# A change to a kernel

A Trainium2 kernel in raw Bass. Each change is traced through the code before it is run; then its result is given, and at the end why.

## The kernel

This version passes the check below. Parts that the changes do not touch are left out, as marked.

~~~python
from contextlib import ExitStack
from math import pi
import concourse.bass as bass
from concourse import mybir
F32 = mybir.dt.float32
BF16 = mybir.dt.bfloat16
I32 = mybir.dt.int32
ALU = mybir.AluOpType
ACT = mybir.ActivationFunctionType
AX_X = mybir.AxisListType.X
P = 128
D = 128
FE = 32
J = 8
CH = P * J
HALF = CH // 2
W = 80
SLOTS = 7
# ... lines 19 to 21 left out
ROW = 1 + D
# ... lines 23 to 28 left out
def gnn_kernel(nc, x, src, dst, edge_attr, edge_weight, node_vec, time_w, time_b, Wx, bx, Wq, bq, Wk, bk,
# ... lines 30 to 51 left out
    with ExitStack() as whole:
        def sb(name, shape, dt=F32, ctx=whole):
            return ctx.enter_context(nc.sbuf_tensor(name, shape, dt))
        def sem(name, ctx=whole):
            return ctx.enter_context(nc.semaphore(name))
        def val(eng, v):
            return v if isinstance(v, int) else eng.snap(v)
        def again(eng, s, v):
            if not isinstance(v, int) or v > 0:
                eng.wait_ge(s, v)
        ident = sb("ident", [P, P])
        ones = sb("ones", [P, P])
        iota_row = sb("iota_row", [P, W])
# ... lines 65 to 76 left out
        early = whole.enter_context(ExitStack())
# ... lines 78 to 89 left out
        def pipelined(e, *stages):
            most = max(lag for lag, _ in stages)
# ... lines 92 to 105 left out
        layer0 = whole.enter_context(ExitStack())
# ... lines 107 to 111 left out
        with ExitStack() as ctx:
# ... lines 113 to 136 left out
            ps = [ctx.enter_context(nc.psum_tensor(f"psA{k}", [P, 512], F32)) for k in range(8)]
# ... lines 138 to 158 left out
            steps = ctx.enter_context(ExitStack())
            block = steps.enter_context(nc.Block())
# ... lines 161 to 163 left out
            def _(e):
# ... lines 165 to 190 left out
            def _(e):
# ... lines 192 to 194 left out
                e.memset(ones[:, :], 1.0).then_inc(consts, 1)
# ... lines 196 to 198 left out
                e.iota(iota_row[:, :], pattern=[[1, W]], base=0, channel_multiplier=0,
# ... lines 200 to 203 left out
            def _(e):
# ... lines 205 to 208 left out
                def turn_x(g, k):
# ... lines 210 to 216 left out
                    for b in range(GB):
                        mm = e.transpose(p_xT[k][:, b * P:(b + 1) * P], rows[:, b, :], ident[:, :])
                    mm.then_inc(xT_full, 1)
                def make_h(g, k):
# ... lines 221 to 227 left out
                    for b in range(GB):
                        mm = e.matmul(p_rows[k][:, b * D:(b + 1) * D], xT[k][:, b * P:(b + 1) * P], wxT[:, :], start=True, stop=True)
                    mm.then_inc(rows_full, 1)
# ... lines 231 to 236 left out
            def _(e):
# ... lines 238 to 272 left out
            def _(e):
                e.memset(eps_c[:, :], EPS)
                e.wait_ge(dst_in, 32)
                for k, op in enumerate((ALU.min, ALU.max)):
                    e.tensor_reduce(ends_a[:, k, :], dst_a[:, :, :], AX_X, op).then_inc(ends_done, 1)
                    e.tensor_reduce(ends_z[:, k:k + 1], dst_z[:, :], AX_X, op).then_inc(ends_done, 1)
                def copy_rows(g, k):
# ... lines 280 to 283 left out
                    e.tensor_tensor(h_rows[k][:, :, 1:ROW], p_rows[k][:, :].rearrange("p (b d) -> p b d", d=D),
                                    bx_b[:, :].unsqueeze(1).broadcast_to([P, GB, D]), ALU.add).then_inc(rows_done, 1)
# ... lines 286 to 293 left out
                e.scalar_tensor_tensor(out=aT[:, :], in0=ident[:, :], scalar=-GAMMA, in1=dT[:, :], op0=ALU.mult, op1=ALU.add)
                e.wait_ge(loads, LOADS)
                e.tensor_scalar(tw_b[:, :], tw_raw[:, :], 1.0 / (2.0 * pi), None, ALU.mult)
                e.tensor_scalar(tb_b[:, :], tb_raw[:, :], 1.0 / (2.0 * pi), 0.25, ALU.mult, ALU.add)
# ... lines 298 to 301 left out
                e.tensor_reduce(span_m[:, :], span_r[:, :], AX_X, ALU.max).then_inc(ends_done, 1)
# ... lines 303 to 307 left out
        def move_windows():
            with ExitStack() as ctx:
                block = ctx.enter_context(nc.Block())
                @block.vector
                def _(e):
                    e.tensor_scalar(start_b[:, :], start_b[:, :], float(W), float(N), ALU.add, ALU.min).then_inc(moved, 1)
# ... lines 314 to 319 left out
        def shift(c, k):
            return c[0] + (c[1] + k) // SLOTS, (c[1] + k) % SLOTS
        def number(c):
            return c[0] * SLOTS + c[1]
        def is_last(c):
            return isinstance(c[0], int) and number(c) == NCH - 1
        def is_first(c):
            return isinstance(c[0], int) and number(c) == 0
        def gathered(c, r):
            skipped = 16 * SKIP if c[1] == SLOTS - 1 else 0
            return c[0] * (16 * J) + r * (TURNS * 16 * J - skipped) + (16 * J - (skipped if is_last(c) else 0))
# ... lines 331 to 340 left out
        with ExitStack() as ctx:
# ... lines 342 to 370 left out
            p_turn = [ctx.enter_context(nc.psum_tensor(f"p_turn{k}", [P, 512], F32)) for k in range(4)]
            level, p_iota, p_tb = p_turn[3][:, 0:W], p_turn[3][:, W:2 * W], p_turn[3][:, 2 * W:2 * W + FE]
            p_score = [ctx.enter_context(nc.psum_tensor(f"p_score{k}", [P, J // 2, W], F32)) for k in range(2)]
            p_sum = ctx.enter_context(nc.psum_tensor("p_sum", [P, 2, W], F32))
            p_small = ctx.enter_context(nc.psum_tensor("p_small", [P, P + 2 * W], F32))
# ... lines 376 to 415 left out
            added = sem("added")
            cut_done = sem("cut_done")
            ready = sem("ready")
            fixed = sem("fixed0")
            READY = 3 * SLOTS + 3
            with ExitStack() as c2:
                block = c2.enter_context(nc.Block())
                @block.gpsimd
                def _(e):
# ... lines 425 to 429 left out
                def _(e):
                    e.memset(p_sum[:, :, :], 0.0).then_inc(ready, 1)
# ... lines 432 to 434 left out
            def layer0_round(r):
                at_first = isinstance(r, int)
                base = r * TURNS
                with ExitStack() as c2:
                    block = c2.enter_context(nc.Block())
# ... lines 440 to 444 left out
                    def _(e):
# ... lines 446 to 451 left out
                        def load_window(c):
                            u = c[1]
                            start = pick(e, number(c))
# ... lines 455 to 457 left out
                            e.dma_start(top_d[u][W:W + 1, :, :], qk_table[2 * FE:A2, 1, bass.ds(start, W)].unsqueeze(1).broadcast_to([1, 2, W])).then_inc(win_in[u], 16)
                        def load_src(c):
                            u = c[1]
                            at = LAST if is_last(c) else val(e, number(c) * CH)
                            by_p = "(j p) -> p j" if is_last(c) else "(p j) -> p j"
                            again(e, rows_in[u], val(e, gathered_before(c, r)))
                            e.sem_inc(passed, 1)
                            with nc.allow_non_contiguous_dma(reason="order of the last chunk's edges"):
                                e.dma_start(src_i[u][:, :], src[bass.ds(at, CH)].rearrange(by_p, j=J)).then_inc(src_in[u], 16)
                        def load_src_ahead(c):
                            i, u = c
                            if not (isinstance(i, int) and number(c) + AHEAD >= NCH):
                                load_src(shift(c, AHEAD))
                        def load_edges(c):
                            i, u = c
                            at = LAST if is_last(c) else val(e, number(c) * CH)
                            by_p = "(j p) -> p j" if is_last(c) else "(p j) -> p j"
                            again(e, sum_full, val(e, count(c) - SLOTS + 1))
                            e.sem_inc(passed, 1)
                            with nc.allow_non_contiguous_dma(reason="order of the last chunk's edges"):
                                e.dma_start(when[u][:, :], edge_weight[bass.ds(at, CH)].rearrange(by_p, j=J)).then_inc(loaded[u], 16)
                                e.dma_start(feat[u][:, :, :], edge_attr[bass.ds(at, CH), :].rearrange("(j p) f -> p j f" if is_last(c) else "(p j) f -> p j f", j=J)).then_inc(loaded[u], 16)
# ... lines 480 to 503 left out
                    def _(e):
                        def gather(c):
# ... lines 506 to 510 left out
                            for j in range(SKIP if is_last(c) else 0, J):
# ... lines 512 to 516 left out
                    def _(e):
                        def turn(c):
# ... lines 519 to 523 left out
                            for k in range(J // 2):
                                mm = e.transpose(p_turn[2][:, k * P:(k + 1) * P], rest[u][:, k, 0:2 * FE, :].rearrange("p f q -> p (f q)"), ident[:, :])
                            mm.then_inc(turn_full[2], 1)
                            for h in range(2):
                                again(e, turn_done[h], n0)
                                for k in range(4):
                                    mm = e.transpose(p_turn[h][:, k * P:(k + 1) * P], he[u][:, 4 * h + k, 1:ROW], ident[:, :])
                                mm.then_inc(turn_full[h], 1)
                        def scores(c):
# ... lines 533 to 537 left out
                            for h in range(2):
                                e.wait_ge(turn_done[h], n1)
                                again(e, masked[h], n0)
                                for k in (0, 2):
                                    pair = (4 * h + k) // 2
                                    e.matmul(p_score[h][:, k:k + 2, :], heT2[:, pair * P:(pair + 1) * P], qk_two[u][:, :, :], start=True, stop=False)
                                    for j in (4 * h + k, 4 * h + k + 1):
                                        mm = e.matmul(p_score[h][:, j % 4, :], heT1[:, j * P:(j + 1) * P], qk_win[u][:, :], start=False, stop=(j % 2 == 1))
                                mm.then_inc(score_full[h], 1)
# ... lines 547 to 551 left out
                        def spread_top(c):
                            e.wait_ge(top_d_done, val(e, count(c) + 1))
                            e.matmul(p_tops, ones[0:W + 1, :], top_d[c[1]][:, :, :], start=True, stop=True).then_inc(top_full, 1)
                        def sums(c):
# ... lines 556 to 559 left out
                            again(e, added, val(e, n))
                            for j in range(J):
                                e.matmul(p_sum[:, 0, :], he[u][:, j, 1:ROW], prob[:, j, :], start=(j == 0), stop=(j == J - 1))
                            for j in range(J):
                                mm = e.matmul(p_sum[0:A2, 1, :], rest[u][:, j // 2, :, j % 2], prob[:, j, :], start=(j == 0), stop=(j == J - 1))
                            mm.then_inc(sum_full, 1)
                        def step(c):
                            turn_top(c)
                            spread_top(c)
                            if not is_last(c):
                                scores(shift(c, 1))
                                if not is_last(shift(c, 1)):
                                    turn(shift(c, 2))
                            if not is_first(c):
                                sums(shift(c, -1))
# ... lines 575 to 596 left out
                    def _(e):
                        def times(c):
# ... lines 599 to 602 left out
                            part = rest[u][:, :, FE:2 * FE, :]
                            e.activation(part, part, ACT.Sin, scale=-2.0 * pi).then_inc(he_done, 1)
# ... lines 605 to 613 left out
                        def exps(c):
# ... lines 615 to 617 left out
                            start = pick(e, number(c))
# ... lines 619 to 625 left out
                        def step(c):
                            if not is_last(c):
                                copy_turns(shift(c, 1))
                                if not is_last(shift(c, 1)):
                                    times(shift(c, 2))
# ... lines 631 to 649 left out
                    def _(e):
                        def phases(c):
# ... lines 652 to 660 left out
                            e.tensor_tensor(turns_w[:, :, :, :], dist[:, :].rearrange("p (k q) -> p k q", q=2).unsqueeze(2).broadcast_to([P, J // 2, FE, 2]),
                                            tw_b[:, :].unsqueeze(1).unsqueeze(3).broadcast_to([P, J // 2, FE, 2]), ALU.mult).then_inc(turns_w_done, 1)
                            e.wait_ge(turns_w_done, n1)
                            e.tensor_tensor(turns[:, :, :, :], turns_w[:, :, :, :], p_tb.unsqueeze(1).unsqueeze(3).broadcast_to([P, J // 2, FE, 2]),
                                            ALU.add).then_inc(turns_done, 1)
                            e.wait_ge(turns_done, n1)
                            e.tensor_scalar(turns_r[:, :, :, :], turns[:, :, :, :], ROUND, None, ALU.add).then_inc(turns_r_done, 1)
                            e.wait_ge(turns_r_done, n1)
                            e.scalar_tensor_tensor(out=rest[u][:, :, FE:2 * FE, :], in0=turns_r[:, :, :, :], scalar=-ROUND,
                                                   in1=turns[:, :, :, :], op0=ALU.add, op1=ALU.subtract).then_inc(phase_done, 1)
                        def places(c):
# ... lines 672 to 675 left out
                            if is_last(c):
# ... lines 677 to 680 left out
                            e.tensor_scalar(in_win[:, :], dst_c[u][:, :], start_b[:, bass.ds(number(c), 1)], None, ALU.subtract).then_inc(in_win_done, 1)
                        def others(c):
# ... lines 683 to 687 left out
                            e.tensor_tensor(other[:, :, :], in_win[:, :].unsqueeze(2).broadcast_to([P, J, W]),
                                            p_iota.unsqueeze(1).broadcast_to([P, J, W]), ALU.not_equal).then_inc(other_done, 1)
                        def masks(c):
# ... lines 691 to 694 left out
                            for h in range(2):
                                e.wait_ge(score_full[h], n1)
                                e.scalar_tensor_tensor(out=score[:, 4 * h:4 * h + 4, :], in0=other[:, 4 * h:4 * h + 4, :], scalar=NEVER,
                                                       in1=p_score[h][:, :, :], op0=ALU.mult, op1=ALU.add).then_inc(masked[h], 1)
                            for h in range(2):
                                e.wait_ge(masked[h], n1)
                            e.tensor_reduce(top_j[:, :], score[:, :, :].rearrange("p j w -> p w j"), AX_X, ALU.max).then_inc(top_j_done, 1)
                        def tops_of_nodes(c):
                            e.wait_ge(topT_full, val(e, count(c) + 1))
                            e.tensor_reduce(top_n[:, :], p_topT, AX_X, ALU.max).then_inc(top_n_done, 1)
# ... lines 705 to 708 left out
                        def pick_start(c):
                            if c[1] == 0 and not is_first(c):
                                starts["two before"] = pick(e, number(shift(c, -2)))
                                starts["before"] = pick(e, number(shift(c, -1)))
# ... lines 713 to 717 left out
                            starts["now"] = pick(e, number(c))
                        def belows(c):
# ... lines 720 to 731 left out
                            e.tensor_tensor(prob_of(c)[:, :, :], score[:, :, :], level.unsqueeze(1).broadcast_to([P, J, W]),
                                            ALU.subtract).then_inc(below_done, 1)
                        def fades(c, start):
                            n = count(c)
                            n0, n1 = val(e, n), val(e, n + 1)
                            here = acc[:, :, bass.ds(start, W)]
                            again(e, added, n0)
                            e.wait_ge(fade_done, n1)
                            e.tensor_tensor(here, here, fade[:, :].unsqueeze(1).broadcast_to([P, 2, W]), ALU.mult).then_inc(faded, 1)
                        def add(c, start):
                            n1 = val(e, count(c) + 1)
                            here = acc[:, :, bass.ds(start, W)]
                            e.wait_ge(faded, n1)
                            e.wait_ge(sum_full, n1)
                            e.tensor_tensor(here, here, p_sum[:, :, :], ALU.add).then_inc(added, 1)
                        def step(c):
                            if not is_last(c):
                                places(shift(c, 1))
                            tops_of_nodes(c)
                            if not is_last(c):
                                others(shift(c, 1))
                            pick_start(c)
                            diagonals(c)
                            if not is_last(c) and not is_last(shift(c, 1)):
                                phases(shift(c, 2))
                            if not is_first(c):
                                if not is_first(shift(c, -1)):
                                    add(shift(c, -2), starts["two before"])
                                fades(shift(c, -1), starts["before"])
                            belows(c)
                            if not is_last(c):
                                masks(shift(c, 1))
# ... lines 764 to 768 left out
                        if at_first:
                            pipelined(e, (1, copy_k1))
                            e.wait_ge(k2_done, NG)
                            e.tensor_copy(p_iota, iota_row[:, :]).then_inc(fixed, 1)
                            e.tensor_copy(p_tb, tb_b[:, :]).then_inc(fixed, 1)
                            e.wait_ge(fixed, 2)
# ... lines 775 to 780 left out
                        add((TURNS - 1, SLOTS - 2), starts["before"])
                        fades((TURNS - 1, SLOTS - 1), starts["now"])
                        add((TURNS - 1, SLOTS - 1), starts["now"])
            layer0_round(0)
            spread_out = nc.values_load(span_i[0:1, 0:1], min_val=0, max_val=N)
            with nc.If(spread_out >= W):
# ... lines 787 to 789 left out
                with ExitStack() as c2:
                    block = c2.enter_context(nc.Block())
                    @block.sync
                    def _(e):
                        e.dma_start(start_b[:, :], start_dram[0, :].partition_broadcast(P)).then_inc(back_in, 16)
                    @block.vector
                    def _(e):
                        e.wait_ge(back_in, 16)
                        e.tensor_copy(start_i[:, :], start_b[0:1, :])
        with ExitStack() as c2:
            block = c2.enter_context(nc.Block())
            @block.sync
            def _(e):
# ... lines 803 to 814 left out
        with ExitStack() as ctx:
            X = sb("X", [P, BLOCKS, D], ctx=ctx)
# ... lines 817 to 841 left out
            ps = [ctx.enter_context(nc.psum_tensor(f"psC{k}", [P, 512], F32)) for k in range(8)]
            p_val, p_anti, p_out, p_x1, p_p, p_r, p_w, _ = ps
# ... lines 844 to 856 left out
            block = ctx.enter_context(nc.Block())
            LOADS2 = 16 * 8
            @block.sync
            def _(e):
# ... lines 861 to 903 left out
            def _(e):
# ... lines 905 to 912 left out
                def keep(g, k):
# ... lines 914 to 916 left out
                    e.tensor_tensor(x1_rows[:, bass.ds(blk, GB), :], xn[k][:, :, :],
                                    bn2_h[:, :].unsqueeze(1).broadcast_to([P, GB, D]), ALU.add).then_inc(s["rows_kept"], 1)
# ... lines 919 to 926 left out
            def _(e):
# ... lines 928 to 935 left out
                def turn_out(g, k):
                    e.wait_ge(s["outT_done"], val(e, g + 1))
                    again(e, s["y_done"], val(e, g))
                    for b in range(GB):
                        mm = e.transpose(p_out[:, b * P:(b + 1) * P], outT[k][:, b * P:(b + 1) * P], ident[:, :])
                    mm.then_inc(s["out_full"], 1)
                def turn_x1(g, k):
                    e.wait_ge(s["xn_done"], val(e, g + 1))
                    again(e, s["x1T_done"], val(e, g))
                    for b in range(GB):
                        mm = e.transpose(p_x1[:, b * P:(b + 1) * P], xn[k][:, b, :], ident[:, :])
                    mm.then_inc(s["x1_full"], 1)
                def tables(g, k):
# ... lines 949 to 952 left out
                    for i, (p, full, done) in enumerate(((p_p, "p_full", "p_done"), (p_r, "r_full", "r_done"))):
                        again(e, s[done], n0)
                        for b in range(GB):
                            mm = e.matmul(p[:, b * D:(b + 1) * D], x1T_g[k][:, b * P:(b + 1) * P], we1[:, i, :], start=True, stop=True)
                        mm.then_inc(s[full], 1)
# ... lines 958 to 963 left out
            def _(e):
# ... lines 965 to 982 left out
                    again(e, s["kept"], val(e, g - 1))
                    again(e, s["r_full"], val(e, g - 1))
                    e.sem_inc(passed, 1)
                    e.activation(x1T_g[k][:, :], p_x1[:, :], ACT.Copy).then_inc(s["x1T_done"], 1)
                def copy_p(g, k):
                    e.wait_ge(s["p_full"], val(e, g + 1))
                    again(e, p_out_d[k], val(e, (g - k) * 8))
                    e.sem_inc(passed, 1)
                    e.activation(p_rows[k][:, :, :], p_p[:, :].rearrange("p (b d) -> p b d", d=D), ACT.Copy).then_inc(s["p_done"], 1)
                pipelined(e, (2, roots), (3, copy_x1), (0, update), (0, outs), (3, copy_p))
            @block.vector
            def _(e):
                def pres(g, k):
                    n0, n1 = val(e, g), val(e, g + 1)
                    e.wait_ge(rden_in[k], val(e, (g - k) * 8 + 16))
                    e.wait_ge(s["val_full"], n1)
                    e.tensor_tensor(mean_v[:, :], p_val[:, :], rden_b[k][:, :], ALU.mult).then_inc(s["mean_done"], 1)
                    e.wait_ge(s["mean_done"], n1)
                    e.wait_ge(s["anti_full"], n1)
                    again(e, s["upd_done"], n0)
                    e.tensor_tensor(pre[:, :], p_anti[:, :], mean_v[:, :], ALU.add).then_inc(s["pre_done"], 1)
                def add_update(g, k):
                    at = place(e, g, G)
                    n0, n1 = val(e, g), val(e, g + 1)
                    e.wait_ge(s["upd_done"], n1)
                    again(e, s["outT_done"], n0)
                    e.tensor_tensor(h2[:, :], hT[:, bass.ds(at, G)], upd[:, :], ALU.add).then_inc(s["h2_done"], 1)
                def moments(g, k):
                    blk = place(e, g, GB)
                    n0, n1 = val(e, g), val(e, g + 1)
                    if isinstance(g, int) and g == 0:
                        e.wait_ge(x_in, 48)
                        e.wait_ge(loads, LOADS2)
                    e.wait_ge(s["out_full"], n1)
                    again(e, s["xn_done"], val(e, g - 1))
                    e.tensor_tensor(y[k][:, :, :], X[:, bass.ds(blk, GB), :], p_out[:, :].rearrange("p (b d) -> p b d", d=D), ALU.add).then_inc(s["y_done"], 1)
                    e.wait_ge(s["y_done"], n1)
                    again(e, s["mv_done"], n0)
                    for b in range(GB):
                        op = e.bn_stats(stats[:, b, :], y[k][:, b, :])
                    op.then_inc(s["stats_done"], 1)
                    e.wait_ge(s["stats_done"], n1)
                    e.sem_inc(passed, 1)
                    for b in range(GB):
                        op = e.bn_aggr(mv[k][:, b, :], stats[:, b, :])
                    op.then_inc(s["mv_done"], 1)
                def normal(g, k):
                    n0, n1 = val(e, g), val(e, g + 1)
                    e.wait_ge(s["root_done"], n1)
                    again(e, s["xn_done"], n0)
                    e.reciprocal(rstd[:, :], std[k][:, :]).then_inc(s["rstd_done"], 1)
                    e.wait_ge(s["rstd_done"], n1)
                    again(e, s["kept"], val(e, g - 1))
                    again(e, s["x1_full"], val(e, g - 1))
                    for b in range(GB):
                        op = e.tensor_scalar(xn[k][:, b, :], y[k][:, b, :], mv[k][:, b, 0:1], rstd[:, b:b + 1], ALU.subtract, ALU.mult)
                    op.then_inc(s["xn_done"], 1)
                def copy_r(g, k):
                    e.wait_ge(s["r_full"], val(e, g + 1))
                    again(e, r_out_d[k], val(e, (g - k) * 8))
                    e.tensor_tensor(r_rows[k][:, :, :], p_r[:, :].rearrange("p (b d) -> p b d", d=D),
                                    be1_b[:, :].unsqueeze(1).broadcast_to([P, GB, D]), ALU.add).then_inc(s["r_done"], 1)
                e.wait_ge(den_io, 32)
                e.tensor_scalar(den_e[:, :], den[:, :], 1.0e-16, None, ALU.add).then_inc(s["den_done"], 1)
                e.wait_ge(s["den_done"], 1)
                e.reciprocal(rden[:, :], den_e[:, :]).then_inc(s["rden_done"], 1)
                pipelined(e, (0, pres), (1, moments), (2, normal), (0, add_update), (3, copy_r))
                e.wait_ge(w_full, 1)
                e.tensor_copy(we2T[:, :], p_w[:, 0:P]).then_inc(w_done, 1)
                e.wait_ge(w_full, 2)
                e.tensor_copy(we2n[:, :], p_w[:, P:2 * P])
                e.tensor_copy(be2n[:, :], p_w[0:1, 2 * P:3 * P])
        with ExitStack() as ctx:
            msg = [sb(f"msg{k}", [P, J, D], ctx=ctx) for k in range(SLOTS)]
            src_i = [sb(f"src1_{k}", [P, J], I32, ctx=ctx) for k in range(SLOTS)]
            dst_c = [sb(f"dst1_{k}", [P, J], I32, ctx=ctx) for k in range(SLOTS)]
            r_win = [sb(f"r_win{k}", [W, D], ctx=ctx) for k in range(SLOTS)]
            hot = [sb(f"hot{k}", [P, J, W], ctx=ctx) for k in range(SLOTS)]
            dst_row = [sb(f"dst_row{k}", [W, CH], I32, ctx=ctx) for k in range(SLOTS)]
            node_c = sb("node_c", [W, 1], ctx=ctx)
# ... lines 1063 to 1072 stand in the diff
            rows_in = [sem(f"rows1_in{k}") for k in range(SLOTS)]
            in_win_done = sem("in_win_done")
            hot_done = sem("hot_done")
            hotT_done = sem("hotT_done")
            counted = sem("counted1")
            edge_full = [sem(f"edge_full{h}") for h in range(2)]
            both_done = [sem(f"both_done{h}") for h in range(2)]
            relu_done = sem("relu_done")
            sum_full = sem("sum1_full")
            added = sem("added1")
            added2 = sem("added2")
            cut_done = sem("cut1_done")
            fixed = sem("fixed1")
            def layer1_round(r):
                at_first = isinstance(r, int)
                base = r * TURNS
                with ExitStack() as c2:
# ... lines 1090 to 1095 stand in the diff
                            u = c[1]
                            at = LAST if is_last(c) else val(e, number(c) * CH)
                            by_p = "(j p) -> p j" if is_last(c) else "(p j) -> p j"
                            again(e, rows_in[u], val(e, gathered_before(c, r)))
                            e.sem_inc(passed, 1)
                            with nc.allow_non_contiguous_dma(reason="order of the last chunk's edges"):
                                e.dma_start(src_i[u][:, :], src[bass.ds(at, CH)].rearrange(by_p, j=J)).then_inc(src_in[u], 16)
                        def load_src_ahead(c):
                            i, u = c
                            if not (isinstance(i, int) and number(c) + AHEAD >= NCH):
                                load_src(shift(c, AHEAD))
                        def load_window(c):
                            u = c[1]
                            at = LAST if is_last(c) else val(e, number(c) * CH)
                            by_p = "(j p) -> p j" if is_last(c) else "(p j) -> p j"
                            start = pick(e, number(c))
                            again(e, sum_full, val(e, count(c) - SLOTS + 1))
                            e.sem_inc(passed, 1)
                            with nc.allow_non_contiguous_dma(reason="order of the last chunk's edges"):
                                e.dma_start(dst_c[u][:, :], dst[bass.ds(at, CH)].rearrange(by_p, j=J)).then_inc(loaded[u], 16)
                            e.dma_start(dst_row[u][:, :], dst[bass.ds(at, CH)].partition_broadcast(W)).then_inc(loaded[u], 16)
                            e.dma_start(r_win[u][:, :], r_table[bass.ds(start, W), :]).then_inc(loaded[u], 16)
                        def load(c):
                            load_window(c)
                            load_src_ahead(c)
                        def load_apart(c):
                            load_window(c)
                            if c[1] + AHEAD >= SLOTS:
                                load_src_ahead(c)
                        for u in range(SLOTS):
                            load_src((0, u))
                        chunks(e, load, apart_first=load_apart)
                    @block.gpsimd
                    def _(e):
                        def gather(c):
                            u = c[1]
                            e.wait_ge(src_in[u], val(e, (c[0] + base) * 16 + 16))
                            e.sem_inc(passed, 1)
                            again(e, sum_full, val(e, count(c) - SLOTS + 1))
                            e.sem_inc(passed, 1)
                            for j in range(SKIP if is_last(c) else 0, J):
                                e.indirect_dma_start(
                                    out=msg[u][:, j, :], out_offset=None, in_=p_table[:, :],
                                    in_offset=bass.IndirectOffsetOnAxis(ap=src_i[u][:, j:j + 1], axis=0)).then_inc(rows_in[u], 16)
                        chunks(e, gather)
                    @block.tensor
                    def _(e):
# ... lines 1143 to 1152 stand in the diff
                        def sums(c):
                            u = c[1]
                            n = count(c)
                            n0, n1 = val(e, n), val(e, n + 1)
                            e.wait_ge(relu_done, n1)
                            e.wait_ge(hot_done, n1)
# ... lines 1159 to 1176 stand in the diff
                    def _(e):
                        def relus(c):
                            u = c[1]
                            e.wait_ge(both_done[1], val(e, count(c) + 1))
                            e.sem_inc(passed, 1)
                            e.activation(msg[u][:, :, :], msg[u][:, :, :], ACT.Relu).then_inc(relu_done, 1)
                        chunks(e, relus)
                    @block.vector
                    def _(e):
                        def hots(c):
                            i, u = c
                            n = count(c)
                            n0, n1 = val(e, n), val(e, n + 1)
                            e.wait_ge(loaded[u], val(e, (i + base) * 48 + 48))
                            again(e, hot_done, n0)
                            if is_last(c):
                                e.memset(dst_c[u][:, 0:DUP // P], -1).then_inc(cut_done, 1)
                                e.memset(dst_c[u][0:DUP % P, DUP // P:DUP // P + 1], -1).then_inc(cut_done, 1)
                                e.memset(dst_row[u][:, 0:DUP], -1).then_inc(cut_done, 1)
                                e.wait_ge(cut_done, val(e, r * 3 + 3))
                            e.tensor_scalar(in_win[:, :], dst_c[u][:, :], start_b[:, bass.ds(number(c), 1)], None, ALU.subtract).then_inc(in_win_done, 1)
# ... lines 1198 to 1206 stand in the diff
                            n1 = val(e, count(c) + 1)
                            e.wait_ge(rows_in[u], val(e, gathered(c, r)))
# ... lines 1209 to 1215 stand in the diff
                            start = pick(e, number(c))
                            again(e, added, n0)
# ... lines 1218 to 1231 stand in the diff
                        if at_first:
                            e.tensor_copy(p_iota[:, :], iota_row[:, :]).then_inc(fixed, 1)
                            e.tensor_tensor(node_sq[:, :], ident[0:W, 0:W], iota_row[0:W, :], ALU.mult).then_inc(fixed, 1)
                            e.wait_ge(fixed, 2)
# ... lines 1236 to 1241 stand in the diff
            spread_out = nc.values_load(span_i[0:1, 0:1], min_val=0, max_val=N)
            with nc.If(spread_out >= W):
                with nc.Fori(1, ROUNDS) as w:
                    move_windows()
                    layer1_round(w)
        with ExitStack() as ctx:
            hid = [sb(f"hid{k}", [P, G], ctx=ctx) for k in range(2)]
            y = [sb(f"y1_{k}", [P, GB, D], ctx=ctx) for k in range(2)]
            stats = sb("stats1", [P, GB, 6], ctx=ctx)
            mv = sb("mv_last", [P, GB, 2], ctx=ctx)
            std = sb("std_last", [P, GB], ctx=ctx)
            rstd = sb("rstd1", [P, GB], ctx=ctx)
            shift_n = sb("shift_n1", [P, GB], ctx=ctx)
            o_rows = [sb(f"o_rows{k}", [P, GB, D], ctx=ctx) for k in range(2)]
            ps = [ctx.enter_context(nc.psum_tensor(f"psE{k}", [P, 512], F32)) for k in range(4)]
            p_hid, p_mesh = ps[0:2], ps[2:4]
            names = "hid_full hid_done mesh_full y_done stats_done mv_done root_done rstd_done shift_done o_done".split()
            s = {n: sem(n + "1") for n in names}
            o_out = [sem(f"o_out{k}") for k in range(2)]
            block = ctx.enter_context(nc.Block())
            @block.sync
            def _(e):
                def store(g, k):
                    at = val(e, g * G)
                    e.wait_ge(s["o_done"], val(e, g + 1))
                    e.sem_inc(passed, 1)
                    if isinstance(g, int) and g == NG - 1:
                        e.dma_start(out[FULL * P:N, :], o_rows[k][0:REST, 0, :]).then_inc(o_out[k], 16)
                    else:
                        e.dma_start(out[bass.ds(at, G), :].rearrange("(b p) d -> p b d", p=P), o_rows[k][:, :, :]).then_inc(o_out[k], 16)
                pipelined(e, (2, store))
                e.wait_ge(o_out[0], 16 * (NG - NG // 2))
                e.wait_ge(o_out[1], 16 * (NG // 2))
            @block.tensor
            def _(e):
                def hidden(g, k):
                    at = place(e, g, G)
                    again(e, s["hid_done"], val(e, g - 1))
                    e.matmul(p_hid[k][:, :], wn1[:, 0, :], x1T[:, bass.ds(at, G)], start=True, stop=False)
                    e.matmul(p_hid[k][:, :], we2n[:, :], acc[:, 0, bass.ds(at, G)], start=False, stop=False)
                    e.matmul(p_hid[k][:, :], be2n[:, :], acc[0:1, 1, bass.ds(at, G)], start=False, stop=True).then_inc(s["hid_full"], 1)
                def mesh(g, k):
                    e.wait_ge(s["hid_done"], val(e, g + 1))
                    again(e, s["y_done"], val(e, g - 1))
                    for b in range(GB):
                        mm = e.matmul(p_mesh[k][:, b * D:(b + 1) * D], hid[k][:, b * P:(b + 1) * P], wn2[:, :], start=True, stop=True)
                    mm.then_inc(s["mesh_full"], 1)
                pipelined(e, (0, hidden), (1, mesh))
            @block.scalar
            def _(e):
                def relus(g, k):
                    again(e, s["mesh_full"], val(e, g - 1))
                    e.wait_ge(s["hid_full"], val(e, g + 1))
                    e.sem_inc(passed, 1)
                    e.activation(hid[k][:, :], p_hid[k][:, :], ACT.Relu, bias=bn1_c[:, 0:1]).then_inc(s["hid_done"], 1)
                def roots(g, k):
                    e.wait_ge(s["mv_done"], val(e, g + 1))
                    again(e, s["rstd_done"], val(e, g))
                    e.sem_inc(passed, 1)
                    e.activation(std[:, :], mv[:, :, 1:2].rearrange("p b o -> p (b o)"), ACT.Sqrt, bias=eps_c[:, 0:1]).then_inc(s["root_done"], 1)
                def normal(g, k):
                    e.wait_ge(s["shift_done"], val(e, g + 1))
                    again(e, o_out[k], val(e, (g - k) * 8))
                    e.sem_inc(passed, 1)
                    for b in range(GB):
                        op = e.activation(o_rows[k][:, b, :], y[k][:, b, :], ACT.Identity, bias=shift_n[:, b:b + 1], scale=rstd[:, b:b + 1])
                    op.then_inc(s["o_done"], 1)
                pipelined(e, (2, normal), (0, relus), (1, roots))
            @block.vector
            def _(e):
                def moments(g, k):
                    blk = place(e, g, GB)
                    n0, n1 = val(e, g), val(e, g + 1)
                    e.wait_ge(s["mesh_full"], n1)
                    again(e, s["o_done"], val(e, g - 1))
                    e.scalar_tensor_tensor(out=y[k][:, :, :], in0=x1_rows[:, bass.ds(blk, GB), :], scalar=2.0,
                                           in1=p_mesh[k][:, :].rearrange("p (b d) -> p b d", d=D), op0=ALU.mult, op1=ALU.add).then_inc(s["y_done"], 1)
                    e.wait_ge(s["y_done"], n1)
                    again(e, s["mv_done"], n0)
                    for b in range(GB):
# ... lines 1322 to 1360 left out
~~~

## The check

Each version is built for the chip and then run in the instruction-level simulator with its race detector on. The run must end, and the outputs must be finite and agree with the reference within bounds. A version can fail by a data race, a semaphore race, a deadlock, NaN or inf, wrong values, a read of memory that it has not written, or a refusal by the build. The simulator fills memory that was never written with NaN and refuses most reads of bytes that still belong to an earlier tile.

## Change 1, to the kernel above

~~~diff
--- before.py
+++ after.py
@@ -1063,10 +1063,10 @@
             node_sq = sb("node_sq", [W, W], ctx=ctx)
             in_win = sb("in_win1", [P, J], ctx=ctx)
             counts = sb("counts1", [1, W], ctx=ctx)
-            hotT = sb("hotT", [W, J, P], ctx=ctx)
-            p_edge = [ctx.enter_context(nc.psum_tensor(f"p_edge{k}", [P, 4, D], F32)) for k in range(2)]
-            p_sum = ctx.enter_context(nc.psum_tensor("p_sum1", [P, W], F32))
-            p_count = ctx.enter_context(nc.psum_tensor("p_count", [1, J // 2 * W], F32))
+            hotT_k = [sb(f"hotT{k}", [W, J, P], ctx=ctx) for k in range(3)]
+            p_edge_k = [[ctx.enter_context(nc.psum_tensor(f"p_edge{k}_{h}", [P, 4, D], F32)) for h in range(2)] for k in range(3)]
+            p_bank = ctx.enter_context(nc.psum_tensor("p_bank1", [P, (1 + J // 2) * W], F32))
+            p_sum, p_count = p_bank[:, 0:W], p_bank[0:1, W:(1 + J // 2) * W]
             p_iota = ctx.enter_context(nc.psum_tensor("p_iota", [P, W], F32))
             loaded = [sem(f"loaded1_{k}") for k in range(SLOTS)]
             src_in = [sem(f"src1_in{k}") for k in range(SLOTS)]
@@ -1090,6 +1090,8 @@
                     block = c2.enter_context(nc.Block())
                     def count(c):
                         return (c[0] + base) * SLOTS + c[1]
+                    def third(c):
+                        return c[1] % 2 if c[1] < SLOTS - 1 else 2
                     @block.sync
                     def _(e):
                         def load_src(c):
@@ -1143,10 +1145,11 @@
                         def edges(c):
                             u = c[1]
                             n = count(c)
-                            n0, n1 = val(e, n), val(e, n + 1)
+                            n1 = val(e, n + 1)
+                            hotT, p_edge = hotT_k[third(c)], p_edge_k[third(c)]
                             e.wait_ge(hotT_done, n1)
                             for h in range(2):
-                                again(e, both_done[h], n0)
+                                again(e, both_done[h], val(e, n - 1))
                                 for j in range(4 * h, 4 * h + 4):
                                     mm = e.matmul(p_edge[h][:, j % 4, :], hotT[:, j, :], r_win[u][:, :], start=True, stop=True)
                                 mm.then_inc(edge_full[h], 1)
@@ -1159,18 +1162,19 @@
                             again(e, added, n0)
                             again(e, added2, n0)
                             for j in range(J):
-                                e.matmul(p_sum[:, :], msg[u][:, j, :], hot[u][:, j, :], start=(j == 0), stop=(j == J - 1))
+                                e.matmul(p_sum, msg[u][:, j, :], hot[u][:, j, :], start=(j == 0), stop=(j == J - 1))
                             for h in range(2):
-                                mm = e.matmul(p_count[:, :], ones[:, 0:1], hot[u][:, 4 * h:4 * h + 4, :].rearrange("p j w -> p (j w)"),
+                                mm = e.matmul(p_count, ones[:, 0:1], hot[u][:, 4 * h:4 * h + 4, :].rearrange("p j w -> p (j w)"),
                                               start=(h == 0), stop=(h == 1))
                             mm.then_inc(sum_full, 1)
                         def step(c):
                             if not is_first(c):
                                 sums(shift(c, -1))
-                            if not is_last(c):
-                                edges(shift(c, 1))
+                            if not is_last(c) and not is_last(shift(c, 1)):
+                                edges(shift(c, 2))
                         e.wait_ge(fixed, 3)
                         edges((0, 0))
+                        edges((0, 1))
                         chunks(e, step)
                         sums((TURNS - 1, SLOTS - 1))
                     @block.scalar
@@ -1198,9 +1202,9 @@
                             e.wait_ge(in_win_done, n1)
                             e.tensor_tensor(hot[u][:, :, :], in_win[:, :].unsqueeze(2).broadcast_to([P, J, W]),
                                             p_iota[:, :].unsqueeze(1).broadcast_to([P, J, W]), ALU.is_equal).then_inc(hot_done, 1)
-                            again(e, edge_full[1], n0)
+                            again(e, edge_full[1], val(e, n - 1))
                             row_j = "w (j p) -> w j p" if is_last(c) else "w (p j) -> w j p"
-                            e.tensor_scalar(hotT[:, :, :], dst_row[u][:, :].rearrange(row_j, j=J), start_b[0:W, bass.ds(number(c), 1)], node_c[:, 0:1],
+                            e.tensor_scalar(hotT_k[third(c)][:, :, :], dst_row[u][:, :].rearrange(row_j, j=J), start_b[0:W, bass.ds(number(c), 1)], node_c[:, 0:1],
                                             ALU.subtract, ALU.is_equal).then_inc(hotT_done, 1)
                         def boths(c):
                             i, u = c
@@ -1209,7 +1213,7 @@
                             for h in range(2):
                                 e.wait_ge(edge_full[h], n1)
                                 part = msg[u][:, 4 * h:4 * h + 4, :]
-                                e.tensor_tensor(part, part, p_edge[h][:, :, :], ALU.add).then_inc(both_done[h], 1)
+                                e.tensor_tensor(part, part, p_edge_k[third(c)][h][:, :, :], ALU.add).then_inc(both_done[h], 1)
                         def add(c):
                             n = count(c)
                             n0, n1 = val(e, n), val(e, n + 1)
@@ -1218,14 +1222,14 @@
                             again(e, added2, n0)
                             e.wait_ge(sum_full, n1)
                             here = acc[:, 0, bass.ds(start, W)]
-                            e.tensor_tensor(here, here, p_sum[:, :], ALU.add).then_inc(added, 1)
-                            e.tensor_reduce(counts[:, :], p_count[:, :].rearrange("o (j w) -> o w j", w=W), AX_X, ALU.add).then_inc(counted, 1)
+                            e.tensor_tensor(here, here, p_sum, ALU.add).then_inc(added, 1)
+                            e.tensor_reduce(counts[:, :], p_count.rearrange("o (j w) -> o w j", w=W), AX_X, ALU.add).then_inc(counted, 1)
                             e.wait_ge(counted, n1)
                             here = acc[0:1, 1, bass.ds(start, W)]
                             e.tensor_tensor(here, here, counts[:, :], ALU.add).then_inc(added2, 1)
                         def step(c):
-                            if not is_last(c):
-                                hots(shift(c, 1))
+                            if not is_last(c) and not is_last(shift(c, 1)):
+                                hots(shift(c, 2))
                             boths(c)
                             if not is_first(c):
                                 add(shift(c, -1))
@@ -1236,6 +1240,7 @@
                             e.tensor_reduce(node_c[:, :], node_sq[:, :], AX_X, ALU.add).then_inc(fixed, 1)
                             e.wait_ge(fixed, 3)
                         hots((0, 0))
+                        hots((0, 1))
                         chunks(e, step)
                         add((TURNS - 1, SLOTS - 1))
             layer1_round(0)
~~~

### Trace

1. The diff, hunk by hunk.
 - Allocation: `hotT` becomes three `[W, J, P]` SBUF buffers. `p_edge` becomes three pairs of `[P, 4, D]` PSUM tensors. `p_sum` and `p_count` become column ranges of one tensor `p_bank`. `p_iota` stays.
 - `third(c)` maps slot u to u % 2 for u < 6, and 6 to 2.
 - `edges`: picks buffers by `third(c)`, and waits `both_done[h]` at n-1 instead of n.
 - `sums` writes the `p_sum` and `p_count` views. The PE `step` runs `edges` two chunks ahead, with `edges((0, 1))` in the prologue.
 - `hots`: waits `edge_full[1]` at n-1 and writes `hotT_k[third(c)]`.
 - `boths` reads `p_edge_k[third(c)][h]`.
 - `add` reads the views. The vector `step` runs `hots` two ahead, with `hots((0, 1))` in the prologue.

2. PSUM space. Each `p_edge` tensor is 4*128*4 = 2048 B, one bank, so six banks. `p_bank` is 5*80*4 = 1600 B, one bank. `p_iota` is 320 B. With a bank per tensor the total is 8 of 8. Could `p_iota` share a bank with `p_bank` (1600 + 320 = 1920 B) and collide? Layer 0 has four `p_turn`, two `p_score` of 1280 B, `p_sum` and `p_small`, and carves `level` and `p_iota` out of `p_turn[3]`, which fits eight bank-sized allocations. The old layer-1 trio was also 320 + 1280 + 320 = 1920 B, with `hots` reading `p_iota` while PE wrote `p_sum` and nothing ordering them. Packing would have collided in the version that passed, so the tensors stand in separate banks. This closes.

3. SBUF space. `hotT` goes from 4096 B to 12288 B per partition, +8192 B. The layer-1 tensors shown come to about 28672 (`msg`) + 28672 (`dst_row`) + 17920 (`hot`) + 3584 (`r_win`) + 12288 + roughly 1.1 KB, near 92 KB. The node-sized persistent tensors (`acc`, `x1T`, `x1_rows`) and N are in omitted lines, so no total can be formed. This stays a residual risk, with no printed line against it.

4. Two accumulation groups in `p_bank`. `sums` issues eight matmuls into columns 0..79, `start` on j=0 and `stop` on j=7. Then come two into row 0, columns 80..399 (320 columns), `start` on h=0. Does the second `start` damage the first sum? The Trainium skill's PSUM page says `first_mm` clears bits, not data, over the bank and the written quadrants. The first group has already issued its last matmul, and PE matmuls complete in program order, so no later add to columns 0..79 needs the bits. The h=1 matmul finds the bits set by h=0 in columns 80..399 and adds. The next chunk's j=0 clears again, and its h=0 overwrites. Values are kept. Rows 1..127 of the count columns stay unwritten, but the `p_count` view is `p_bank[0:1, ...]`, so nobody reads them.

5. Can PE write `p_bank` while VectorE reads it? VectorE's `add(n)` starts after `e.wait_ge(sum_full, n1)`, and `sum_full` is incremented on the h=1 count matmul, the last write to the bank. `sums(n+1)` waits `added` and `added2` at n+1. `added2` comes from an instruction issued after `e.wait_ge(counted, n1)`, so both the `p_sum` read and the `p_count` read have finished. Between these points PE only runs `edges`, in other banks. Closed by `again(e, added2, n0)`.

6. Buffer sequence. For n = 0..8 `third` gives 0,1,0,1,0,1,2,0,1. Reuse distances are 2 inside a turn. n=7 takes buffer 0 last used at n=4 (distance 3), n=8 takes 1 last used at n=5 (distance 3), and buffer 2 has distance 7. The smallest is 2. TURNS is added to c[0] between rounds, so a round change looks like a turn change.

7. `hotT` write after read. `hots(n)` waits `edge_full[1]` ≥ n-1, so edges 0..n-2 are done. n=2 waits 1: edges(0) has read buffer 0. n=7 waits 6: edges(5) is done, and edges(4) before it. For n=0 and 1 the values are -1 and 0, which `again` skips, and the buffers are fresh. The h=1 increment covers the h=0 matmuls, since PE completes in order. The older write to the same buffer is covered as well, because PE waited on `hotT_done` for it. Closes.

8. `p_edge` write after read. `edges(n)` waits `both_done[h]` ≥ n-1, so `boths(n-2)` has read its bank h. n=2 waits 1 and n=8 waits 7. At n=7 boths(5) is done, past boths(4), which used pair 0. Each h has its own bank and its own semaphore. While `boths(n)` reads pair `third(n)`, PE may write n+1, another pair, and cannot write n+2 until the read increments. At the turn edge n=5,6,7 use pairs 1,2,0, all distinct. No bank collision.

9. Deadlock by hand.
 - VectorE: hots0, hots1, then step 0: hots2, boths0; step 1: hots3, boths1, add0; step 2: hots4, boths2, add1.
 - PE: edges0, edges1, then edges2; sums0, edges3; sums1, edges4.
 - hots2 needs edges0, which needs only hotT_done 1. edges2 needs hotT_done 3 and both_done 1; boths0 follows hots2 and needs edge_full 1. hots3 needs edges1, which has no both wait. sums0 needs relu0, which needs boths0. add0 needs sums0. edges3 needs hots3 and boths1, both before add0. hots4 needs edge_full 3, and edges2 precedes sums0.
 - Middle trip m: hots(m+2) needs edges(m), issued in PE step m-2, and edges(m) needs boths(m-2). The chain goes only backward.

10. Do loads support two ahead? `load_window(m+2)` waits `sum_full` ≥ m-4, which is sums(m-5). VectorE entering step m has finished add(m-2), so that value is already met. With seven slots the first wrap, c=(0,5) to chunk 7, waits `sum_full` ≥ 1. Source loads precede later window loads on SP: `load_src_ahead(m+1)` waits on the gather of a chunk no later than m+1 if AHEAD ≤ 7. That gather waits `sum_full` ≥ m-5, again past work. AHEAD is in an omitted line, though the `for u in range(SLOTS): load_src((0, u))` prologue fits it.

11. Slot data. `hots(n)` overwrites `hot[u]` last read by sums(n-7). The `loaded[u]` wait covers it, since those DMAs were issued after `sum_full` ≥ n-6. `in_win` is single: `again(e, hot_done, n0)` holds its next write until the previous `hot` op finished. `dst_row[u]` and `r_win[u]` are reloaded after sums(n-7), which PE runs after edges(n-7), itself behind `hotT_done`. `loaded[u]` is waited on at full multiples of 48, and its next increments follow the old chunk's sum, so no wait can be met by a mixture.

12. Last trips and register chunks. At c = NCH-3, `hots` and `edges` take NCH-1; at NCH-2 and NCH-1 the guards skip. Each runs once per chunk. NCH-1 is slot 6, reached from slot 4 of the same turn, so `is_last` sees the same kind of c[0] as c itself. A register c in the turn before reaches only slots 0 and 1 of the last turn. Later rounds: hots((0,1)) with n = 7*base+1 waits 7*base, reached in the round before.

13. Names and operands. All old uses of `hotT`, `p_edge`, `p_sum[:, :]` and `p_count[:, :]` on printed lines are replaced, and `hots` still defines the `n0` that it uses. `p_sum` is 128x80 and `p_count` 1x320, matching their matmuls; the `rearrange` to `o w j` gives 80x4. VectorE ops have one PSUM tensor each: `here` with `p_sum`, and `part` with the edge bank. `hotT_k` writes come before edges reads under the same `third(c)`.

14. Weighing. The riskiest access is the write by `edges(n)` to a pair reused at distance 2, closed by `again(e, both_done[h], val(e, n - 1))`. The shared `p_bank` is closed by the `added2` wait and the sequential groups. The remaining risk is the unseen SBUF total with 8 KiB more. The forecast is a pass.

Verdict before the run: it passes the check (chance of passing: 88 in 100).

### Result

The version passed the check. It also gave the right result on a Trainium2 chip.

## Why change 1 passed

A near version failed with a data race:

~~~text
PsumBankConflict: PSUM bank conflict (core 0): PE WRITE(p_bank1) and the earlier DVE READ(p_bank1) both use PSUM bank 6, partitions 0-31, and nothing orders them: the earlier instruction is DVE instruction #4053 and engine PE is only synchronized with DVE instructions through #4051.
Prior Instruction I-14311 : DVE TensorTensor wait:S[in_win_done]>=4 out=[dt.float32@hot3_set:[[640, 128], [1, 640]]] in=[dt.float32@in_win1_set:[[8, 128], [1, 8], [0, 80]], dt.float32@p_bank1_set+80:[[480, 128], [0, 8], [1, 80]]] op=AluOpType.is_equal  update:S[hot_done]++1
[cut]
~~~

From that version to this one:

~~~diff
--- before.py
+++ after.py
@@ -1066,6 +1066,7 @@
             hotT_k = [sb(f"hotT{k}", [W, J, P], ctx=ctx) for k in range(3)]
             p_edge_k = [[ctx.enter_context(nc.psum_tensor(f"p_edge{k}_{h}", [P, 4, D], F32)) for h in range(2)] for k in range(3)]
-            p_bank = ctx.enter_context(nc.psum_tensor("p_bank1", [P, (2 + J // 2) * W], F32))
-            p_sum, p_iota, p_count = p_bank[:, 0:W], p_bank[:, W:2 * W], p_bank[0:1, 2 * W:(2 + J // 2) * W]
+            p_bank = ctx.enter_context(nc.psum_tensor("p_bank1", [P, (1 + J // 2) * W], F32))
+            p_sum, p_count = p_bank[:, 0:W], p_bank[0:1, W:(1 + J // 2) * W]
+            p_iota = ctx.enter_context(nc.psum_tensor("p_iota", [P, W], F32))
             loaded = [sem(f"loaded1_{k}") for k in range(SLOTS)]
             src_in = [sem(f"src1_in{k}") for k in range(SLOTS)]
@@ -1201,5 +1202,5 @@
                             e.wait_ge(in_win_done, n1)
                             e.tensor_tensor(hot[u][:, :, :], in_win[:, :].unsqueeze(2).broadcast_to([P, J, W]),
-                                            p_iota.unsqueeze(1).broadcast_to([P, J, W]), ALU.is_equal).then_inc(hot_done, 1)
+                                            p_iota[:, :].unsqueeze(1).broadcast_to([P, J, W]), ALU.is_equal).then_inc(hot_done, 1)
                             again(e, edge_full[1], val(e, n - 1))
                             row_j = "w (j p) -> w j p" if is_last(c) else "w (p j) -> w j p"
@@ -1234,5 +1235,5 @@
                                 add(shift(c, -1))
                         if at_first:
-                            e.tensor_copy(p_iota, iota_row[:, :]).then_inc(fixed, 1)
+                            e.tensor_copy(p_iota[:, :], iota_row[:, :]).then_inc(fixed, 1)
                             e.tensor_tensor(node_sq[:, :], ident[0:W, 0:W], iota_row[0:W, :], ALU.mult).then_inc(fixed, 1)
                             e.wait_ge(fixed, 2)
~~~

The easiest place to break this change was the bank of `p_iota`. `hots(shift(c, 2))` reads it well ahead of `sums`, and no wait orders that read against the later PE write to `p_bank`.

The line that keeps it right is `p_iota = ctx.enter_context(nc.psum_tensor("p_iota", [P, W], F32))`. Six `p_edge_k` tensors fill one bank each, `p_bank` is the seventh and `p_iota` the eighth.

The near version packed `p_iota` into `p_bank[:, W:2 * W]`. Its message shows that read: `p_bank1_set+80`, row 480 = (2 + 4) * 80, output `hot3`, `in_win_done` at 4, so `hots` of chunk 3. The PE write is likely `sums` of chunk 0. It waits for `relu_done` and `hot_done` at 1, its `added` waits are skipped at 0, and `hots` of chunk 3 comes after `boths` of chunk 0.

The columns differ, yet the message counts the whole bank 6, partitions 0-31. The Trainium skill's PSUM page states the same rule, by bank and 32-partition quadrant. `p_sum` and `p_count` may share a bank because one engine writes both, and `sum_full`, `added` and `added2` order the reads.

The trace in hindsight. The forecast was right. Step 2 decided it: `p_iota` sits in a bank apart from `p_bank`. Steps 4 and 5 close the remaining sharing of `p_sum` and `p_count`. Step 2 inferred the separate banks from the earlier kernel passing; the near message, with `p_bank1` in bank 6, fits its count of six edge banks. Step 14 named the edge pairs as riskiest, while the near run broke on the `p_iota` read. Step 3 had no SBUF total, N and the node-sized tensors being left out, and step 10 assumed AHEAD is at most 7. The pass settles the space for this build and shows no hang; the value of AHEAD stays unprinted.

To carry over. When PSUM tensors are merged into one bank, check every engine's accesses to each part against the other engines' accesses to any other part, reads included, and also constants read by work that runs chunks ahead; between two engines disjoint columns do not help.
